# A change to a kernel

A Trainium2 kernel in raw Bass. Each change is traced through the code before it is run; then its result is given, and at the end why.

## The inputs

The reference program's inputs, by name, type and shape:

~~~text
x: float32 [2, 1024, 256]
ctx_768: float32 [2, 77, 192]
L0_attn_Wq: float32 [256, 256]
L0_attn_Wk: float32 [256, 256]
L0_attn_Wv: float32 [256, 256]
L0_attn_Wo: float32 [256, 256]
L0_attn_last_k_init: float32 [63, 16, 16]
L0_attn_last_v_init: float32 [63, 16, 16]
L0_xattn_w_q: float32 [256, 1024]
L0_xattn_w_k: float32 [192, 1024]
L0_xattn_w_v: float32 [192, 1024]
L0_xattn_w_out: float32 [1024, 256]
L0_xattn_b_out: float32 [256]
L0_ffn_shared_w1: float32 [256, 1024]
L0_ffn_shared_b1: float32 [1024]
L0_ffn_shared_w2: float32 [1024, 256]
L0_ffn_shared_b2: float32 [256]
L0_ffn_router_w: float32 [256, 8]
L0_ffn_router_b: float32 [8]
L0_ffn_exp_w1: float32 [8, 256, 1024]
L0_ffn_exp_b1: float32 [8, 1024]
L0_ffn_exp_w2: float32 [8, 1024, 256]
L0_ffn_exp_b2: float32 [8, 256]
~~~

## The kernel

This version passes the check below. Parts that the changes do not touch are left out, as marked.

~~~python
import numpy as np
import concourse.bass as bass
from concourse import mybir
from concourse.alu_op_type import AluOpType as ALU
ACT = mybir.ActivationFunctionType
AX = mybir.AxisListType
F32 = mybir.dt.float32
F32R = mybir.dt.float32r
BF16 = mybir.dt.bfloat16
I32 = mybir.dt.int32
U32 = mybir.dt.uint32
P = 128
# ... lines 13 to 17 left out
        self.nc, self.at, self.end = nc, start, end
    def place(self, name, shape, dtype):
        size = int(np.prod(shape[1:])) * (2 if dtype == BF16 else 4)
        t = self.nc.alloc_sbuf_tensor_at(name, shape, dtype, offset=self.at)
        self.at += (size + 63) // 64 * 64
        assert self.at <= self.end, (name, self.at, self.end)
        return t
# ... lines 25 to 35 left out
def decoder_layer(nc, x, ctx, wq, wk, wv, wo, last_k, last_v, xq, xk, xv, xo, xb,
                  sw1, sb1, sw2, sb2, rw, rb, ew1, eb1, ew2, eb2, out):
    B, L, D = x.shape
# ... lines 39 to 41 left out
    W1, H, DH = last_k.shape
    W = W1 + 1
    DC = D // P
    CK, CD = ctx.shape[1:]
    XA = xq.shape[1]
    XH = 16
    XD = XA // XH
# ... lines 49 to 52 left out
    E, _, FF = ew1.shape
    KF = FF // P
    BLOCKS = (2 * TOK) // P + 2 * E
    HG = 4
    PAIRS = H // 2
    HB = P // 2
# ... lines 59 to 67 left out
    ident = keep.place("ident", [P, P], F32)
    identb = keep.place("identb", [P, P], BF16)
    ones = keep.place("ones", [P, P], BF16)
    before = keep.place("before", [P, P], BF16)
# ... lines 72 to 85 left out
    GN = GT * P
    GROUPS = NT // GT
    FRONT = 4
    reg = Region(nc, r1, r3)
# ... lines 90 to 93 left out
    reg = Region(nc, r2, r3)
    Ah = reg.place("Ah", [P, B, DC, FL], F32R)
    Al = reg.place("Al", [P, B, DC, FL], F32R)
    VWh = reg.place("VWh", [P, B, FC, D], F32R)
    VWl = reg.place("VWl", [P, B, FC, D], F32R)
    reg = Region(nc, r3, top)
    WTh = reg.place("WTh", [P, DC, 3 * D], F32R)
# ... lines 101 to 119 stand in the diff
    prob = [reg.place(f"prob{i}", [P, 4, P], F32) for i in range(4)]
    pt = [reg.place(f"pt{i}", [P, 4, P], F32) for i in range(2)]
    den = reg.place("den", [P, 2, H], F32)
    rden = reg.place("rden", [P, 2, H], F32)
    oth = reg.place("oth", [P, 4, 2, HB], F32R)
    otl = reg.place("otl", [P, 4, 2, HB], F32R)
    reg = Region(nc, r1, r2)
# ... lines 127 to 132 left out
    lastk = reg.place("lastk", [W, H, DH], F32)
    reg = Region(nc, r3b, top)
    VZ = P + 2 * CK + P
    VB = reg.place("VB", [P, HP, B, VZ], F32)
    reg = Region(nc, r2, r3)
    xv_sb = reg.place("xv_sb", [P, 2, XA], F32)
    w4 = reg.place("w4", [P, 4, DC, D], F32)
    xq_sb = reg.place("xq_sb", [P, DC, XA], F32)
    wo_pad = reg.place("wo_pad", [P, DC, 2, 2, 4, 32], F32)
    reg = Region(nc, r3, top)
# ... lines 143 to 177 left out
    reg = Region(nc, r3c, top)
# ... lines 179 to 190 left out
    reg = Region(nc, r1 + 4 * WN + 8 * WN, r3)
    ya = reg.place("ya", [P, NT, D], F32)
    yb = reg.place("yb", [P, NT, D], F32)
    PQ = [nc.alloc_psum_tensor(f"PQ{i}", [P, 2, 512], F32) for i in range(4)]
    GT_SHIFTED = 2
    RT_COUNTED = 6 * NT - 2
    rank_ps, total_ps = PQ[3][:, 1, 512 - 2 * E:512 - E], PQ[3][:, 0, 512 - E:512]
    sems = {}
    def sem(name):
        sems[name] = nc.alloc_semaphore(name)
        return sems[name]
# ... lines 202 to 205 left out
        return pe.matmul(o, ll, rh, start=False, stop=stop)
    passed = sem("passed")
    def pass_waits(eng):
        eng.sem_inc(passed, 1)
    ld = {n: sem("ld_" + n) for n in ("x", "w4", "ctx", "last", "lastv", "xq", "xk", "xv", "xo",
# ... lines 211 to 223 stand in the diff
               "x2", "ln3", "xn3", "x3c", "x3T", "x3", "lg", "lgc", "wh", "wl", "b2",
               "sel", "rk", "dst")
    c = {n: sem("c_" + n) for n in c_names}
    rt, rt_act, rt_pe, rt_idx, rt_done = (sem(n) for n in ("rt", "rt_act", "rt_pe", "rt_idx", "rt_done"))
    gt, vw_biased = sem("gt"), sem("vw_biased")
    ld_raw, ld_raw_w1, ld_raw_w2 = sem("ld_raw"), sem("ld_raw_w1"), sem("ld_raw_w2")
    w_high, w1_split, w2_split = sem("w_high"), sem("w1_split"), sem("w2_split")
    zeroed, scattered, z_made = sem("zeroed"), sem("scattered"), sem("z_made")
    f_names = ("xT", "xh", "xl", "up", "add", "act", "hT", "hh", "hl", "dn", "y")
    f = {n: sem("f_" + n) for n in f_names}
    f_x, f_st = sem("f_x"), sem("f_st")
    h_names = ("xT", "xh", "xl", "up", "act", "hh", "hl", "dn", "y")
    h = {n: sem("h_" + n) for n in h_names}
    ld_b, ld_b_pool = sem("ld_b"), sem("ld_b_pool")
    g_y = [sem(f"g_y{t}") for t in range(NT)]
    g_add, g_done = sem("g_add"), sem("g_done")
    credited = [*a.values(), *c.values(), *f.values(), f_st]
    C = CREDIT
    block_ctx = nc.Block()
    block = block_ctx.__enter__()
    CH_WT, CH_WO, CH_CT, CH_KI, CH_WQ, CH_K, CH_V, CH_A, CH_VW = 0, 2, 3, 4, 5, 7, 9, 11, 19
# ... lines 245 to 250 left out
    def _(sp):
        for n, w in enumerate((wq, wk, wv, wo)):
            sp.dma_start(w4[:, n, :, :], w.rearrange("(c p) i -> p c i", p=P)).then_inc(ld["w4"], 16)
        sp.wait_ge(made_steps, 11)
        sp.dma_start(lastk[1:W, :, :], last_k).then_inc(ld["last"], 16)
        sp.dma_start(ctx_sb[:, :, :], ctx.rearrange("b k d -> k b d")).then_inc(ld["ctx"], 16)
        sp.dma_start(vinit[W + 1:P, :], last_v.rearrange("w h d -> w (h d)")).then_inc(ld["lastv"], 16)
# ... lines 258 to 269 left out
        def clear(t, n):
            sp.dma_start(slot_tiles[bass.ds(t, n)].rearrange("t p d -> p t d"),
                         zeros[:, :].unsqueeze(1).broadcast_to([P, n, D])).then_inc(zeroed, 16)
        with sp.Fori(0, NT) as t:
            sp.wait_ge(a["S"], C + t * 4)
            clear(t * E, E)
        clear(NT * E, 2)
        sp.wait_ge(a["x1"], C + NT)
        sp.dma_start(shared_b2[:, :], sb2.rearrange("(o n) -> o n", o=1).broadcast_to([P, D])).then_inc(ld["biases"], 16)
        sp.wait_ge(c["o"], C + NT)
        for e in range(2):
            sp.dma_start(b1_all[:, e, :], eb1[e].rearrange("(o n) -> o n", o=1).broadcast_to([P, FF])).then_inc(ld_b, 16)
            sp.dma_start(b2_all[:, e, :], eb2[e].rearrange("(o n) -> o n", o=1).broadcast_to([P, D])).then_inc(ld_b, 16)
# ... lines 283 to 287 left out
        def load_block(i):
            at = place_of(i)
            sp.dma_start(xf_sb[:, :], slot_tiles[bass.ds(at, 1)].rearrange("t p d -> p (t d)")).then_inc(f_x, 16)
        def store_block(i):
            at = place_of(i)
            sp.dma_start(slot_tiles[bass.ds(at, 1)].rearrange("t p d -> p (t d)"), y_sb[:, :]).then_inc(f_st, 16)
        load_block(0)
        sp.wait_ge(f["xT"], C + 1)
        load_block(1)
        sp.wait_ge(f["xT"], C + 2)
        load_block(2)
        with sp.Fori(1, total) as i:
            sp.wait_ge(f["xT"], C + i + 2)
# ... lines 301 to 323 left out
    def _(pool):
# ... lines 325 to 339 left out
        did(pool.memset(qs[:, :, :], 0.0))
        did(pool.memset(ks[:, :, :], 0.0))
        did(pool.memset(lastk[:, :, :], 0.0))
# ... lines 343 to 345 left out
        for m in (ident, identb):
# ... lines 347 to 350 left out
        for n, base in ((0, 0), (2, -HB)):
            own, prev = window[:, n, :, 0, :], window[:, n, :, 1, :]
            did(pool.affine_select(out=own, in_=own, compare_op=ALU.is_ge, fill=MASKED, base=base,
                                   pattern=[[0, 4], [-1, HB]], channel_multiplier=1))
            did(pool.affine_select(out=prev, in_=prev, compare_op=ALU.is_ge, fill=MASKED, base=-1 - base,
                                   pattern=[[0, 4], [1, HB]], channel_multiplier=-1))
        pool.wait_ge(made_steps, steps)
        did(pool.tensor_copy(window[HB:P, 0, :, :, :], window[HB:P, 2, :, :, :]))
        pool.wait_ge(made_steps, steps)
# ... lines 360 to 375 stand in the diff
        def self_attention(i, par, on, starts=0):
            def normalize(s):
                n, is_on, q = quad(i, par, on, s)
                if is_on:
                    pool.wait_ge(a["rq"], n + 1)
                    pool.tensor_tensor(prob[s][:, :, :], prob[s][:, :, :],
                                       rden[:, q, 4 * s:4 * s + 4].unsqueeze(2).broadcast_to([P, 4, P]), ALU.mult).then_inc(a["nrm"], 1)
            if on[2]:
                n, q = C + (i - 2) * 4 + 3, par
                pool.wait_ge(a["rq"], n + 1)
                pool.tensor_tensor(prob[3][:, :, :], prob[3][:, :, :],
                                   rden[:, q, 12:16].unsqueeze(2).broadcast_to([P, 4, P]), ALU.mult).then_inc(a["nrm"], 1)
            if on[0]:
                first = (starts or type(i) is int and i == 0) and not par
                pool.wait_ge(a["v"], C + i)
                pool.wait_ge(a["pv"], C + (i - 1) * 4 - 2)
                pool.wait_ge(a["ln"], C + i * 4 + (8 if on[3] else 4))
                if on[2]:
                    pool.wait_ge(a["nrm"], C + (i - 1) * 4)
                pass_waits(pool)
                pool.tensor_copy(V0[par][HB:P, :], (vinit if first else V1[1 - par])[HB:P, :]).then_inc(a["vp"], 1)
                pool.wait_ge(a["vp"], C + i + 1)
# ... lines 398 to 402 left out
            if on[0]:
                pool.wait_ge(a["v"], C + i + 1)
                if on[1]:
                    pool.wait_ge(a["nrm"], C + (i - 1) * 4 + 1)
                if on[4]:
                    pool.wait_ge(a["ln"], C + i * 4 + 12)
                pass_waits(pool)
                pool.tensor_copy(V0[par][0:HB, :], V1[par][0:HB, :]).then_inc(a["v0"], 1)
                pool.wait_ge(a["v0"], C + i + 1)
# ... lines 412 to 418 left out
        pool.wait_ge(a["x1"], C + NT)
# ... lines 420 to 425 left out
        def split_half(place, half, highs, done):
# ... lines 427 to 430 left out
            pool.tensor_tensor(low, raw[:, cols], high.bitcast(F32), ALU.subtract).then_inc(done, 1)
# ... lines 432 to 438 left out
        pool.wait_ge(a["x1"], C + NT)
        pool.wait_ge(ld_raw, 32)
        def cross(i, par, on):
            if on[3]:
                pool.wait_ge(c["rd"], C + i - 2)
                pr = prob2[1 - par][:, :, :]
                pool.tensor_tensor(pr, pr, den2[:, 1, :].unsqueeze(2).broadcast_to([P, XH, CK]), ALU.mult).then_inc(c["nrm"], 1)
            if on[1]:
# ... lines 447 to 451 left out
                pool.tensor_tensor(low, raw[:, part], high.bitcast(F32), ALU.subtract).then_inc(c["wl"], 1)
# ... lines 453 to 478 left out
        for e in range(E):
# ... lines 480 to 489 left out
            if e >= 2:
                pool.wait_ge(f["y"], gone + C)
                pass_waits(pool)
                pool.dma_start(b1_all[:, e % 2, :], eb1[e].rearrange("(o n) -> o n", o=1).broadcast_to([P, FF])).then_inc(ld_b_pool, 16)
                pool.dma_start(b2_all[:, e % 2, :], eb2[e].rearrange("(o n) -> o n", o=1).broadcast_to([P, D])).then_inc(ld_b_pool, 16)
# ... lines 495 to 509 left out
    BANKS = ((PQ[0][:, 0, :], 0, 6), (PQ[0][:, 1, :], 6, 12), (PQ[1][:, 0, :], 12, XH))
# ... lines 511 to 526 left out
    def _(pe):
        def begins(n):
            if n >= 4:
                pe.wait_ge(p_act, n - 3)
                pe.wait_ge(p_dve, n - 3)
            return PQ[n % 4]
        pe.wait_ge(made_steps, 14)
        pe.wait_ge(ld["w4"], 64)
        for ch in range(DC):
            ps = begins(CH_WT + ch)
            for n in range(3):
                for r in range(DC):
                    last = pe.transpose(ps[:, n // 2, n % 2 * D + r * P:n % 2 * D + (r + 1) * P],
                                        w4[:, n, r, ch * P:(ch + 1) * P], ident[:, :])
            last.then_inc(p_pe, 1)
        pe.wait_ge(wo_padded, 1)
        ps = begins(CH_WO)
        for g in range(HG):
            for r in range(DC):
                last = pe.transpose(ps[:, g // 2, g % 2 * D + r * P:g % 2 * D + (r + 1) * P],
                                    wo_pad[:, r, g // 2, g % 2, :, :].rearrange("p j k -> p (j k)"), ident[:, :])
        last.then_inc(p_pe, 1)
        pe.wait_ge(ld["ctx"], 16)
        ps = begins(CH_CT)
        for b in range(B):
# ... lines 552 to 563 stand in the diff
            ps = begins(CH_WQ + ch)
            for p in range(4):
                for r in range(DC):
                    last = pe.transpose(ps[:, p // 2, p % 2 * D + r * P:p % 2 * D + (r + 1) * P],
                                        xq_sb[:, r, (4 * ch + p) * P:(4 * ch + p + 1) * P], ident[:, :])
            last.then_inc(p_pe, 1)
        pe.wait_ge(p_act, CH_CT + 1)
        pe.wait_ge(p_dve, CH_CT + 1)
        for first, w_sb, s in ((CH_K, xk_sb, "xk"), (CH_V, xv_sb, "xv")):
            pe.wait_ge(ld[s], 32)
            for ch in range(2):
                ps = begins(first + ch)
                for p in range(4):
                    o = ps[:, p // 2, p % 2 * B * CK:(p % 2 + 1) * B * CK]
                    at = (4 * ch + p) * P
                    pe.matmul(o, w_sb[:, 0, at:at + P], cT[:, 0, :], start=True, stop=False)
                    last = pe.matmul(o, w_sb[0:CD - P, 1, at:at + P], cT[0:CD - P, 1, :], start=False, stop=True)
                last.then_inc(p_pe, 1)
        pe.wait_ge(p_act, CH_K + 2)
        pe.wait_ge(p_dve, CH_K + 2)
        for n in range(8):
            b, ch, half = n // 4, n // 2 % 2, n % 2
            ps = begins(CH_A + n)
            for p in range(4):
                last = pe.matmul(ps[:, p // 2, p % 2 * 2 * CK:(p % 2 + 1) * 2 * CK],
                                 wqT[:, 4 * half + p, ch * P:(ch + 1) * P], KB[:, b, 4 * half + p, :],
# ... lines 590 to 592 left out
        pe.wait_ge(p_act, CH_V + 2)
        pe.wait_ge(p_dve, CH_V + 2)
        for n, (b, c0) in enumerate(VW_CH):
            ps = begins(CH_VW + n)
            for ch in range(c0, min(c0 + 4, FC)):
                M = vw_rows(ch)
                o = ps[0:M, (ch - c0) // 2, (ch - c0) % 2 * D:((ch - c0) % 2 + 1) * D]
                over = [p for p in range(HP) if 2 * CK * p < ch * P + M and 2 * CK * (p + 1) > ch * P]
                for p in over:
                    at = P + ch * P - 2 * CK * p
                    last = pe.matmul(o, VB[:, p, b, at:at + M], xo_sb[:, p, :],
                                     start=p == over[0], stop=p == over[-1])
# ... lines 605 to 612 stand in the diff
                last = pe.transpose(self_qkv[:, 0, D + ch * P:D + (ch + 1) * P], xn[:, ch * P:(ch + 1) * P], ident[:, :])
            last.then_inc(a["xT"], 1)
        def projected(o, m):
            for ch in range(DC):
# ... lines 617 to 626 stand in the diff
                if not on[1]:
# ... lines 628 to 634 stand in the diff
                pe.wait_ge(a["exp"], n - 1)
                ps = self_s[:, s % 2, :]
# ... lines 637 to 646 stand in the diff
                if not (on[1] if s >= 0 else on[2]):
                    return
                s %= 4
                pe.wait_ge(a["nrm"], C + t * 4 + s + 1)
                pe.wait_ge(a[f"ev{s % 2}"], C + t * 2 + s // 2)
                for j in range(4):
                    last = pe.transpose(self_t[:, s % 2, j * P:(j + 1) * P], prob[s][:, j, :], ident[:, :])
                last.then_inc(a["tr"], 1)
            def output(s):
                t, q = (i - 1, 1 - par) if s >= 0 else (i - 2, par)
# ... lines 657 to 660 left out
                if s == 0:
                    pe.wait_ge(a["ol"], C + t)
                    pe.wait_ge(a["vp"], C + t + 1)
                    pe.wait_ge(a["v0"], C + t + 1)
                if s == 2:
# ... lines 666 to 679 stand in the diff
                pe.wait_ge(a["xh"], C + i + 1)
                pe.wait_ge(a["xl"], C + i + 1)
# ... lines 682 to 688 stand in the diff
            scores(1)
            output(-1)
# ... lines 691 to 703 stand in the diff
                pe.wait_ge(a["x1"], C + i - 2)
                for g in range(2):
                    for e in range(2):
                        last = split_product(pe, self_m, (oth[:, 2 * g + e, :, :].rearrange("p b n -> p (b n)"), otl[:, 2 * g + e, :, :].rearrange("p b n -> p (b n)")),
                                             (WOh[:, 2 * g + e, :], WOl[:, 2 * g + e, :]), g + e == 0, g + e == 2)
                last.then_inc(a["op"], 1)
# ... lines 710 to 720 stand in the diff
        sweep_self_attention(pe, self_attention)
        pe.wait_ge(a["x1"], C + NT)
        def cross(i, par, on):
            if on[2]:
                batch = bass.ds((i - 2) // TB, 1)
                pe.wait_ge(c["xh"], C + i - 1)
                pe.wait_ge(c["xl"], C + i - 1)
                for k, (ps, h0, h1) in enumerate(BANKS):
                    pe.wait_ge(c["exp"], C + (i - 3) * 3 + k + 1)
                    for ch in range(DC):
                        right = [m[:, batch, ch, h0 * CK:h1 * CK].rearrange("p b n -> p (b n)") for m in (Ah, Al)]
                        last = split_product(pe, ps[:, 0:(h1 - h0) * CK], (xt2h[:, ch, :], xt2l[:, ch, :]),
                                             right, ch == 0, ch == 1)
                    last.then_inc(c["S"], 1)
            if on[1]:
                pe.wait_ge(c["xn"], C + i)
                pe.wait_ge(c["xl"], C + i - 1)
                pe.wait_ge(c["x3"], C + i - 5)
                for ch in range(DC):
                    last = pe.transpose(cross_x[:, ch * P:(ch + 1) * P], xn2[:, ch * P:(ch + 1) * P], ident[:, :])
                last.then_inc(c["xT"], 1)
# ... lines 742 to 753 left out
            if on[5]:
                pe.wait_ge(c["xn3"], C + i - 4)
                if on[1]:
                    pe.wait_ge(c["xl"], C + i)
# ... lines 758 to 761 left out
            if on[3]:
                pe.wait_ge(c["nrm"], C + i - 2)
# ... lines 764 to 779 left out
            if on[6]:
# ... lines 781 to 785 left out
                pe.matmul(rank_ps, ones[:, :], cum[par][:, :], start=False, stop=True).then_inc(c["rk"], 1)
# ... lines 787 to 791 left out
        def group_transposes(g):
            pe.wait_ge(c["x3c"], C + NT)
            pe.wait_ge(h["xl"], g)
# ... lines 795 to 798 left out
            last.then_inc(h["xT"], 1)
        def group_up(g):
            pe.wait_ge(h["xl"], g + 1)
            for pair, bank in enumerate(pair_banks):
                for k in range(2):
                    for ch in range(DC):
                        at = ch * FF + (2 * pair + k) * P
# ... lines 806 to 822 left out
        def routed_up(e):
            place = 1 + e % 2
            for n in range(2):
                for ch in range(DC):
                    at = ch * FF + n * 512
# ... lines 828 to 830 left out
        def routed_transposes(i):
# ... lines 832 to 834 left out
            last.then_inc(f["xT"], 1)
        def routed_down(e, i):
# ... lines 837 to 839 left out
            for k in range(KF):
                at = DC * FF + k * D
# ... lines 842 to 863 left out
        for e in range(E):
            end = pe.value_load(ends[0:1, e:e + 1], min_val=2 * (e + 1), max_val=BLOCKS)
            pe.wait_ge(w1_split, e + 1)
            pe.wait_ge(f["xl"], C + begin + 1)
# ... lines 868 to 873 left out
            with pe.Fori(begin + 1, end) as i:
                pe.wait_ge(f["xl"], C + i + 1)
# ... lines 876 to 888 left out
    def _(act):
        def copy(o, i, scale=1.0):
            return nc.scalar.activation(o, i, ACT.Copy, scale=scale)
        act.dma_start(rw_sb[:, :, :], rw.rearrange("(c p) e -> p c e", p=P)).then_inc(ld["small"], 16)
        act.dma_start(rb_all[:, :], rb.rearrange("(o n) -> o n", o=1).broadcast_to([P, E])).then_inc(ld["small"], 16)
        act.dma_start(b_out[:, :], xb.rearrange("(o n) -> o n", o=1).broadcast_to([P, D])).then_inc(ld["small"], 16)
# ... lines 895 to 901 stand in the diff
        act.wait_ge(p_pe, CH_WO + 1)
        copy(WOh[:, :, :].rearrange("p (a g) n -> p a (g n)", a=2), PQ[CH_WO][:, :, :]).then_inc(p_act, 1)
# ... lines 904 to 910 stand in the diff
        act.wait_ge(kv_made, 2)
        for first in (CH_K, CH_V):
            for ch in range(2):
                act.wait_ge(p_pe, first + ch + 1)
                for q in range(2):
                    for r in range(2):
                        half = slice(r * XD, (r + 1) * XD)
                        src = PQ[(first + ch) % 4][half, 0, q * B * CK:(q + 1) * B * CK].rearrange("p (b k) -> p b k", b=B)
                        p = 4 * ch + q
                        if first == CH_K:
                            last = copy(KB[half, :, p, r * CK:(r + 1) * CK], src, XD ** -0.5)
                        else:
                            last = copy(VB[half, p, :, P + r * CK:P + (r + 1) * CK], src)
                last.then_inc(p_act, 1)
        for n in range(8):
            b, ch, half = n // 4, n // 2 % 2, n % 2
            act.wait_ge(p_pe, CH_A + n + 1)
            copy(Ah[:, b, ch, half * HALF:(half + 1) * HALF].rearrange("p (a n) -> p a n", a=2),
                 PQ[(CH_A + n) % 4][:, :, 0:HALF // 2]).then_inc(p_act, 1)
        for n, (b, c0) in enumerate(VW_CH):
            act.wait_ge(p_pe, CH_VW + n + 1)
            ps = PQ[(CH_VW + n) % 4]
            if c0 == 0:
                act.wait_ge(vw_biased, b + 1)
            if c0 + 4 <= FC:
                last = copy(VWh[:, b, c0:c0 + 4, :].rearrange("p (a c) d -> p a (c d)", a=2), ps[:, :, :])
            else:
                copy(VWh[:, b, c0, :], ps[:, 0, 0:D])
# ... lines 939 to 946 stand in the diff
            def exponentials(s):
                if not on[1]:
                    return
                n, _, q = quad(i, par, on, s)
                act.wait_ge(a["max"], n + 1)
                act.wait_ge(a["tr"], n - 3)
                for j in range(4):
                    u = 4 * s + j
                    last = nc.scalar.activation(prob[s][:, j, :], self_s[:, s % 2, j * P:(j + 1) * P], ACT.Exp,
                                                bias=negm[:, q, u:u + 1], accum_out=den[:, q, u:u + 1])
                last.then_inc(a["exp"], 1)
            def evicted(s):
                t = i - 1 if s >= 0 else i - 2
                if not (on[1] if s >= 0 else on[2]):
                    return
                n = C + t * 4 + s % 4
# ... lines 963 to 996 stand in the diff
        sweep_self_attention(act, self_attention)
        act.wait_ge(a["x1"], C + NT)
        def cross(i, par, on):
            if on[6]:
                act.wait_ge(c["xn3"], C + i - 5)
                copy(XN3[:, bass.ds(i - 6, 1), :].rearrange("p t d -> p (t d)"), XN3c[:, :]).then_inc(c["x3c"], 1)
# ... lines 1003 to 1005 left out
            for k, (ps, h0, h1) in enumerate(BANKS):
                if on[2]:
                    act.wait_ge(c["max"], C + (i - 2) * 3 + k + 1)
                    for h in range(h0, h1):
                        last = nc.scalar.activation(prob2[par][:, h, :], ps[:, (h - h0) * CK:(h - h0 + 1) * CK], ACT.Exp,
                                                    bias=negm2[:, h:h + 1], accum_out=den2[:, 0, h:h + 1])
                    last.then_inc(c["exp"], 1)
                if on[1] and k == 0:
                    act.wait_ge(c["xT"], C + i)
                    act.wait_ge(c["S"], C + (i - 1) * 3)
                    copy(xt2h[:, :, :], cross_x.rearrange("p (c n) -> p c n", c=DC)).then_inc(c["xh"], 1)
            if on[5]:
                act.wait_ge(c["x3T"], C + i - 4)
                copy(x3t[:, :, :], cross_x3.rearrange("p (c n) -> p c n", c=DC)).then_inc(c["x3"], 1)
# ... lines 1020 to 1030 left out
        def group(g):
            act.wait_ge(h["xT"], g + 1)
            copy(gxh[:, :, :].rearrange("p c n -> p (c n)"), group_x).then_inc(h["xh"], 1)
        def group_high(g, pair):
# ... lines 1035 to 1037 left out
            copy(hth[:, 2 * pair:2 * pair + 2, :].rearrange("p k n -> p (k n)"), pair_banks[pair]).then_inc(h["hh"], 1)
        def group_gelu(g):
            for pair, bank in enumerate(pair_banks):
                act.wait_ge(h["up"], 4 * g + pair + 1)
                for k in range(2):
                    half = bank[:, k * GN:(k + 1) * GN]
                    kf = 2 * pair + k
                    nc.scalar.activation(half, half, ACT.Gelu, bias=shared_b1[:, kf:kf + 1]).then_inc(h["act"], 1)
# ... lines 1046 to 1062 left out
        def routed_x(i):
            act.wait_ge(f["xT"], C + i + 1)
            copy(fxh[:, :, :], ffn_x.rearrange("p (c n) -> p c n", c=DC)).then_inc(f["xh"], 1)
        def routed(i):
# ... lines 1067 to 1069 left out
            for n in range(2):
                act.wait_ge(f["hT"], C + i * 2 + n + 1)
                copy(hth[:, 4 * n:4 * n + 4, 0:P], down_t[:, n, :].rearrange("p (a n) -> p a n", a=4)).then_inc(f["hh"], 1)
# ... lines 1073 to 1085 left out
    @block.vector
    def _(dve):
        def less_high(o, whole, high):
            return dve.tensor_tensor(o, whole, high.bitcast(F32), ALU.subtract)
        dve.memset(KB[:, :, :, :], 0.0).then_inc(kv_made, 1)
# ... lines 1091 to 1103 stand in the diff
        dve.wait_ge(p_act, CH_WO + 1)
        less_high(WOl[:, :, :].rearrange("p (a g) n -> p a (g n)", a=2), PQ[CH_WO][:, :, :],
                  WOh[:, :, :].rearrange("p (a g) n -> p a (g n)", a=2)).then_inc(p_dve, 1)
# ... lines 1107 to 1113 stand in the diff
        dve.wait_ge(kv_made, 2)
        for first in (CH_K, CH_V):
            for ch in range(2):
                dve.wait_ge(p_pe, first + ch + 1)
                for q in range(2):
                    for r in range(2):
                        half = slice(r * XD, (r + 1) * XD)
                        src = PQ[(first + ch) % 4][half, 1, q * B * CK:(q + 1) * B * CK].rearrange("p (b k) -> p b k", b=B)
                        p = 4 * ch + 2 + q
                        if first == CH_K:
                            last = dve.tensor_scalar(KB[half, :, p, r * CK:(r + 1) * CK], src, XD ** -0.5, None, ALU.mult)
                        else:
                            last = dve.tensor_copy(VB[half, p, :, P + r * CK:P + (r + 1) * CK], src)
                last.then_inc(p_dve, 1)
        for n in range(8):
            b, ch, half = n // 4, n // 2 % 2, n % 2
            cols = slice(half * HALF, (half + 1) * HALF)
            dve.wait_ge(p_act, CH_A + n + 1)
            less_high(Al[:, b, ch, cols].rearrange("p (a n) -> p a n", a=2), PQ[(CH_A + n) % 4][:, :, 0:HALF // 2],
                      Ah[:, b, ch, cols].rearrange("p (a n) -> p a n", a=2)).then_inc(p_dve, 1)
        for n, (b, c0) in enumerate(VW_CH):
            ps = PQ[(CH_VW + n) % 4]
            if c0 == 0:
                dve.wait_ge(ld["small"], 48)
                dve.wait_ge(p_pe, CH_VW + n + 1)
                dve.tensor_tensor(ps[0:CK, 0, 0:D], ps[0:CK, 0, 0:D], b_out[0:CK, :], ALU.add).then_inc(vw_biased, 1)
            dve.wait_ge(p_act, CH_VW + n + 1)
# ... lines 1141 to 1143 left out
            else:
                less_high(VWl[:, b, c0, :], ps[:, 0, 0:D], VWh[:, b, c0, :])
                last = less_high(VWl[0:FLAST, b, c0 + 1, :], ps[0:FLAST, 0, D:2 * D], VWh[0:FLAST, b, c0 + 1, :])
            last.then_inc(p_dve, 1)
        def layer_norm_steps(o, tile, st, s, free):
# ... lines 1149 to 1157 left out
            def normalized(t):
                dve.wait_ge(s, C + t * 4 + 4)
                dve.wait_ge(free, C + t)
                return dve.tensor_scalar(o, tile(t), st[:, 6:7], st[:, 8:9], ALU.subtract, ALU.mult)
            return moments, variance, normalized
        dve.wait_ge(p_pe, CHUNKS)
        dve.wait_ge(ld["x"], 16)
        moments, variance, normalized = layer_norm_steps(xn[:, :], tile_of, stats, a["ln"], a["xT"])
# ... lines 1166 to 1175 stand in the diff
        def x_low(t):
            dve.wait_ge(a["xh"], C + t + 1)
            less_high(xtl[:, :, :], self_qkv[:, 0, D:2 * D].rearrange("p (c n) -> p c n", c=DC), xth[:, :, :]).then_inc(a["xl"], 1)
        def self_attention(i, par, on, starts=0):
            def peaks(s):
                if not on[1]:
                    return
                n, _, q = quad(i, par, on, s)
                dve.wait_ge(a["S"], n + 1)
                dve.tensor_reduce(negm[:, q, 4 * s:4 * s + 4], self_s[:, s % 2, :].rearrange("p (j n) -> p j n", j=4),
                                  AX.X, ALU.max, negate=True).then_inc(a["max"], 1)
            def inverse_sums(s):
                t, q = (i - 1, 1 - par) if s >= 0 else (i - 2, par)
# ... lines 1189 to 1191 left out
                dve.wait_ge(a["exp"], C + t * 4 + s + 1)
                dve.reciprocal(rden[:, q, 4 * s:4 * s + 4], den[:, q, 4 * s:4 * s + 4]).then_inc(a["rq"], 1)
            def evicted(s):
                t = i - 1 if s >= 0 else i - 2
                if not (on[1] if s >= 0 else on[2]):
                    return
                n = C + t * 4 + s % 4
                dve.wait_ge(a["tr"], n + 1)
                dve.wait_ge(a["pv"], n - 1)
                dve.tensor_copy(pt[0][:, :, :].rearrange("p j n -> p (j n)"), self_t[:, 0, :]).then_inc(a["ev0"], 1)
            evicted(-2)
            peaks(0)
            inverse_sums(-1)
            if on[4]:
                ln_steps[0](i + 2)
# ... lines 1207 to 1222 stand in the diff
                dve.wait_ge(a["oh"], C + i - 1)
                less_high(otl[:, :, :, :].rearrange("p c b n -> p b c n"), self_o.rearrange("p (b c n) -> p b c n", b=2, c=4),
                          oth[:, :, :, :].rearrange("p c b n -> p b c n")).then_inc(a["ol"], 1)
            peaks(2)
# ... lines 1227 to 1234 stand in the diff
                xt = tile_of(i - 2)
                dve.tensor_tensor(xt, self_m, xt, ALU.add).then_inc(a["x1"], 1)
            if on[4]:
                ln_steps[2](i + 2)
            peaks(3)
# ... lines 1240 to 1249 stand in the diff
        sweep_self_attention(dve, self_attention)
        dve.wait_ge(a["x1"], C + NT)
        dve.wait_ge(ld["small"], 48)
        done = 0
        def route(ins):
            nonlocal done
            done += 1
            ins.then_inc(rt, 1)
            return done
        def cross(i, par, on):
            def low(k):
# ... lines 1261 to 1264 left out
                if k < 2:
                    last = less_high(ptl[:, c0:c1, :], cross_t[k].rearrange("p (a n) -> p a n", a=4), pth[:, c0:c1, :])
                else:
                    less_high(ptl[:, c0, :], cross_t[k][:, 0:P], pth[:, c0, :])
                    last = less_high(ptl[0:FLAST, c0 + 1, :], cross_t[k][0:FLAST, P:2 * P], pth[0:FLAST, c0 + 1, :])
                last.then_inc(c["pl"], 1)
            def peak(k):
                if not on[2]:
                    return
                ps, h0, h1 = BANKS[k]
                dve.wait_ge(c["exp"], C + (i - 3) * 3 + k + 1)
                dve.wait_ge(c["S"], C + (i - 2) * 3 + k + 1)
# ... lines 1277 to 1315 left out
            if on[1]:
                dve.wait_ge(c["xh"], C + i)
                less_high(xt2l[:, :, :], cross_x.rearrange("p (c n) -> p c n", c=DC), xt2h[:, :, :]).then_inc(c["xl"], 1)
# ... lines 1319 to 1332 left out
            if on[2]:
                dve.wait_ge(c["exp"], C + (i - 1) * 3)
                dve.wait_ge(c["nrm"], C + i - 2)
                dve.reciprocal(den2[:, 1, :], den2[:, 0, :]).then_inc(c["rd"], 1)
            if on[0]:
                normalized(i).then_inc(c["xn"], 1)
        moments, variance, normalized = layer_norm_steps(xn2[:, :], tile_of, stats2, c["ln"], c["xT"])
# ... lines 1340 to 1349 left out
        def gates_shifted():
            dve.tensor_tensor(shifted, logits[:, :, :], first.broadcast_to([P, NT, E]), ALU.subtract).then_inc(gt, 1)
            dve.tensor_tensor(p2[0][:, :, :], best[:, :, 0:2], first.broadcast_to([P, NT, 2]), ALU.subtract).then_inc(gt, 1)
# ... lines 1353 to 1386 left out
        def split_group(g):
            dve.wait_ge(h["xh"], g + 1)
            less_high(gxl[:, :, :].rearrange("p c n -> p (c n)"), group_x, gxh[:, :, :].rearrange("p c n -> p (c n)")).then_inc(h["xl"], 1)
# ... lines 1390 to 1411 left out
        def routed_split(i):
            dve.wait_ge(f["xh"], C + i + 1)
            less_high(fxl[:, :, :], ffn_x.rearrange("p (c n) -> p c n", c=DC), fxh[:, :, :]).then_inc(f["xl"], 1)
# ... lines 1415 to 1443 left out
        def combine(t):
            dve.wait_ge(g_y[t], 32)
            dve.scalar_tensor_tensor(X[:, t, :], ya[:, t, :], gate[:, t, 0:1], X[:, t, :], ALU.mult, ALU.add).then_inc(g_add, 1)
            dve.wait_ge(g_add, 2 * t + 1)
            dve.scalar_tensor_tensor(X[:, t, :], yb[:, t, :], gate[:, t, 1:2], X[:, t, :], ALU.mult, ALU.add).then_inc(g_add, 1)
# ... lines 1449 to 1487 left out
~~~

## The check

Each version is built for the chip and then run in the instruction-level simulator with its race detector on. The run must end, and the outputs must be finite and agree with the reference within bounds. A version can fail by a data race, a semaphore race, a deadlock, NaN or inf, wrong values, a read of memory that it has not written, or a refusal by the build. The simulator fills memory that was never written with NaN and refuses most reads of bytes that still belong to an earlier tile.

## Change 1, to the kernel above

~~~diff
--- before.py
+++ after.py
@@ -101,19 +101,19 @@
     WTl = reg.place("WTl", [P, DC, 3 * D], F32R)
     WOh = reg.place("WOh", [P, HG, D], F32R)
     WOl = reg.place("WOl", [P, HG, D], F32R)
-    kinit = reg.place("kinit", [P, PAIRS, W], F32R)
+    kinit = reg.place("kinit", [P, HG, W], F32)
     vinit = reg.place("vinit", [P, D], F32)
     window = reg.place("window", [P, 3, 4, 2, HB], BF16)
-    qs = reg.place("qs", [P, H, 64], F32)
-    ks = reg.place("ks", [P, H, 64], F32)
+    qs = reg.place("qs", [P, H, 32], F32)
+    ks = reg.place("ks", [P, H, 32], F32)
     r3b = reg.at
     xn = reg.place("xn", [P, D], F32)
     xth = reg.place("xth", [P, DC, P], F32R)
     xtl = reg.place("xtl", [P, DC, P], F32R)
     stats = reg.place("stats", [P, 16], F32)
     idle = Region(nc, r1 + 4 * WN, r2)
-    Q = [idle.place(f"Q{i}", [P, PAIRS, 2, 2, HB], F32R) for i in range(2)]
-    K = idle.place("K", [P, PAIRS, 4, HB], F32R)
+    Q = [idle.place(f"Q{i}", [P, HG, 2, HB], F32) for i in range(2)]
+    K = idle.place("K", [P, HG, 4, HB], F32)
     V0 = [reg.place(f"V0_{i}", [P, D], F32) for i in range(2)]
     V1 = [reg.place(f"V1_{i}", [P, D], F32) for i in range(2)]
     negm = reg.place("negm", [P, 2, H], F32)
@@ -211,13 +211,12 @@
                                       "small", "biases")}
     made = sem("made")
     made_steps = sem("made_steps")
-    v_made = sem("v_made")
     kv_made = sem("kv_made")
     p_pe, p_act, p_dve = sem("p_pe"), sem("p_act"), sem("p_dve")
     wo_padded = sem("wo_padded")
-    ks_hi, ks_lo, ks_dup = sem("ks_hi"), sem("ks_lo"), sem("ks_dup")
-    a_names = ("ln", "xn", "xT", "xh", "xl", "q", "kv", "hq", "lq", "hk", "lk", "v", "v0", "vp", "qT", "qE", "qO",
-               "kT", "kA", "kB", "S", "max", "exp", "rq", "nrm", "tr", "ev0", "ev1", "pv", "oh", "ol", "op", "x1")
+    ks_last = sem("ks_last")
+    a_names = ("ln", "xn", "xT", "xh", "xl", "q", "kv", "qs", "ks", "v", "v0", "vp", "qT", "qE",
+               "kT", "kE", "S", "max", "exp", "rq", "nrm", "tr", "ev0", "ev1", "pv", "oh", "ol", "op", "x1")
     a = {n: sem("a_" + n) for n in a_names}
     a_k0 = sem("a_k0")
     c_names = ("ln", "xn", "xT", "xh", "xl", "S", "max", "exp", "rd", "nrm", "pT", "ph", "pl", "o",
@@ -360,16 +359,10 @@
         for half in range(2):
             did(pool.tensor_copy(window[:, 1, :, half, :], window[:, 0, :, 1 - half, :]))
         pool.wait_ge(made_steps, steps)
-        pool.wait_ge(ks_hi, 1)
-        pool.tensor_copy(ks[0:W, :, 32:48], ks[0:W, :, 0:16]).then_inc(ks_dup, 1)
         pool.wait_ge(ld["lastv"], 16)
         pool.sem_inc(made, 1)
         pool.wait_ge(p_pe, CHUNKS)
         pool.wait_ge(p_act, CHUNKS)
-        pool.wait_ge(ks_dup, 1)
-        for i in range(2):
-            pool.memset(Q[i][HB:P, :, :, 0, :].bitcast(F32), 0.0).then_inc(made, 1)
-        pool.wait_ge(made, 3)
         def inverse_deviation(st, s, t):
             pool.wait_ge(s, C + t * 4 + 3)
             pool.tensor_tensor(st[:, 8:9], st[:, 7:8], minus_half[:, :], ALU.pow).then_inc(s, 1)
@@ -552,12 +545,11 @@
             pe.transpose(ps[:, 0, b * CK:(b + 1) * CK], ctx_sb[:, b, 0:P], ident[0:CK, 0:CK])
             last = pe.transpose(ps[0:CD - P, 1, b * CK:(b + 1) * CK], ctx_sb[:, b, P:CD], ident[0:CK, 0:CK])
         last.then_inc(p_pe, 1)
-        pe.wait_ge(ks_dup, 1)
-        pe.wait_ge(ks_lo, 1)
+        pe.wait_ge(ks_last, 1)
         ps = begins(CH_KI)
-        for p in range(H // 2):
-            last = pe.transpose(ps[:, p // 4, p % 4 * W:(p % 4 + 1) * W],
-                                ks[0:W, 2 * p:2 * p + 2, :].rearrange("p h k -> p (h k)"), ident[0:W, 0:W])
+        for p in range(HG):
+            last = pe.transpose(ps[:, p // 2, p % 2 * W:(p % 2 + 1) * W],
+                                ks[0:W, 4 * p:4 * p + 4, :].rearrange("p h k -> p (h k)"), ident[0:W, 0:W])
         last.then_inc(p_pe, 1)
         pe.wait_ge(ld["xq"], 16)
         for ch in range(2):
@@ -605,8 +597,7 @@
             last.then_inc(p_pe, 1)
         pe.wait_ge(p_act, CHUNKS)
         pe.wait_ge(p_dve, CHUNKS)
-        pe.wait_ge(made, 3)
-        pe.wait_ge(v_made, 2)
+        pe.wait_ge(made, 1)
         def turned(t):
             pe.wait_ge(a["xn"], C + t + 1)
             for ch in range(DC):
@@ -617,10 +608,10 @@
                 last = split_product(pe, o, (xth[:, ch, :], xtl[:, ch, :]),
                                      (WTh[:, ch, m * D:(m + 1) * D], WTl[:, ch, m * D:(m + 1) * D]), ch == 0, ch == 1)
             return last
-        def stacked(m, half, done):
-            for p in range(4):
-                last = pe.transpose(self_qkv[:, half, p * P:(p + 1) * P],
-                                    m[:, 8 * half + 2 * p:8 * half + 2 * p + 2, :].rearrange("p h k -> p (h k)"), ident[:, :])
+        def stacked(o, m, done):
+            for p in range(HG):
+                last = pe.transpose(o[:, p * P:(p + 1) * P],
+                                    m[:, 4 * p:4 * p + 4, :].rearrange("p h k -> p (h k)"), ident[:, :])
             last.then_inc(done, 1)
         def self_attention(i, par, on, starts=0):
             def scores(s):
@@ -628,7 +619,7 @@
                     return
                 n, _, q = quad(i, par, on, s)
                 if s == 0:
-                    for name in ("qE", "qO", "kA", "kB"):
+                    for name in ("qE", "kE"):
                         pe.wait_ge(a[name], C + i)
                     if starts and par:
                         pe.wait_ge(a_k0, starts + 1)
@@ -637,10 +628,11 @@
                 second, g = s // 2, s % 2
                 pe.matmul(ps, identb[:, :], window[:, second, :, :, :].rearrange("p j e n -> p (j e n)"), start=True, stop=False)
                 for j in range(4):
-                    p = 4 * g + j
-                    keys = K[:, p, q:q + 3:2, :] if second else K[:, p, q:4 - q:3 - 2 * q, :]
-                    last = pe.matmul(ps[:, j * P:(j + 1) * P], Q[q][:, p, second, :, :].rearrange("p e n -> p (e n)"), keys,
-                                     start=False, stop=j == 3)
+                    for e in range(2):
+                        r = (2 * g + e) * 32
+                        keys = K[r:r + 32, j, q:q + 3:2, :] if second else K[r:r + 32, j, q:4 - q:3 - 2 * q, :]
+                        last = pe.matmul(ps[e * HB:(e + 1) * HB, j * P:(j + 1) * P], Q[q][r:r + 32, j, second, :], keys,
+                                         start=False, stop=j == 3)
                 last.then_inc(a["S"], 1)
             def transposed(s):
                 t = i - 1 if s >= 0 else i - 2
@@ -666,14 +658,14 @@
                     pe.wait_ge(a["v"], C + t + 1)
                 values = (V1 if s >= 2 else V0)[q]
                 for j in range(4):
-                    p = 4 * (s % 2) + j
-                    last = pe.matmul(self_o[32 * j:32 * j + 32, s * P:(s + 1) * P], values[:, 32 * p:32 * p + 32],
+                    at = 64 * j + 32 * (s % 2)
+                    last = pe.matmul(self_o[32 * j:32 * j + 32, s * P:(s + 1) * P], values[:, at:at + 32],
                                      pt[s % 2][:, j, :], start=True, stop=True)
                 last.then_inc(a["pv"], 1)
             transposed(-2)
             scores(0)
             if on[0]:
-                pe.wait_ge(a["kA"], C + i)
+                pe.wait_ge(a["qE"], C + i)
             if on[3]:
                 turned(i + 1)
             if on[0]:
@@ -682,7 +674,7 @@
                 projected(self_qkv[:, 0, 0:D], 0).then_inc(a["q"], 1)
             output(-2)
             if on[0]:
-                pe.wait_ge(a["kB"], C + i)
+                pe.wait_ge(a["kE"], C + i)
                 projected(self_qkv[:, 1, 0:D], 1)
                 projected(self_qkv[:, 1, D:2 * D], 2).then_inc(a["kv"], 1)
             transposed(-1)
@@ -691,13 +683,13 @@
             transposed(0)
             scores(2)
             if on[0]:
-                pe.wait_ge(a["lq"], C + i + 1)
+                pe.wait_ge(a["qs"], C + i + 1)
                 if on[3]:
                     pe.wait_ge(a["xl"], C + i + 2)
-                stacked(qs, 0, a["qT"])
-                pe.wait_ge(a["lk"], C + i + 1)
+                stacked(self_qkv[:, 0, :], qs, a["qT"])
+                pe.wait_ge(a["ks"], C + i + 1)
                 pe.wait_ge(a["v"], C + i + 1)
-                stacked(qs, 1, a["qT"])
+                stacked(self_qkv[:, 1, :], ks, a["kT"])
             if on[2]:
                 pe.wait_ge(a["oh"], C + i - 1)
                 pe.wait_ge(a["ol"], C + i - 1)
@@ -710,11 +702,6 @@
             output(0)
             transposed(1)
             scores(3)
-            if on[0]:
-                pe.wait_ge(a["qE"], C + i + 1)
-                pe.wait_ge(a["qO"], C + i + 1)
-                stacked(ks, 0, a["kT"])
-                stacked(ks, 1, a["kT"])
             output(1)
         turned(0)
         pe.wait_ge(a_k0, 1)
@@ -895,7 +882,7 @@
         act.dma_start(shared_b1[:, :], sb1.rearrange("(k p) -> p k", p=P), allow_slow_non_contiguous=True).then_inc(ld["biases"], 16)
         act.wait_ge(made_steps, 14)
         act.wait_ge(ld["last"], 16)
-        copy(ks[0:W, :, 0:16].bitcast(F32R), lastk[:, :, :]).then_inc(ks_hi, 1)
+        copy(ks[0:W, :, 0:16], lastk[:, :, :]).then_inc(ks_last, 1)
         for ch in range(DC):
             act.wait_ge(p_pe, CH_WT + ch + 1)
             copy(WTh[:, ch, :], PQ[CH_WT + ch][:, :, :].rearrange("p a n -> p (a n)")[:, 0:3 * D]).then_inc(p_act, 1)
@@ -904,7 +891,7 @@
         act.wait_ge(p_pe, CH_CT + 1)
         copy(cT[:, 0, :], PQ[CH_CT % 4][:, 0, 0:B * CK]).then_inc(p_act, 1)
         act.wait_ge(p_pe, CH_KI + 1)
-        copy(kinit[:, 0:4, :], PQ[CH_KI % 4][:, 0, 0:4 * W].rearrange("p (a w) -> p a w", a=4)).then_inc(p_act, 1)
+        copy(kinit[:, 0:2, :], PQ[CH_KI % 4][:, 0, 0:2 * W].rearrange("p (a w) -> p a w", a=2)).then_inc(p_act, 1)
         for ch in range(2):
             act.wait_ge(p_pe, CH_WQ + ch + 1)
             copy(wqT[:, 4 * ch:4 * ch + 2, :], PQ[(CH_WQ + ch) % 4][:, 0, :].rearrange("p (a d) -> p a d", a=2)).then_inc(p_act, 1)
@@ -939,8 +926,7 @@
                 last = copy(VWh[0:FLAST, b, c0 + 1, :], ps[0:FLAST, 0, D:2 * D])
             last.then_inc(p_act, 1)
         act.wait_ge(p_pe, CHUNKS)
-        act.wait_ge(made, 3)
-        act.wait_ge(v_made, 2)
+        act.wait_ge(made, 1)
         def x_high(t):
             copy(xth[:, :, :], self_qkv[:, 0, D:2 * D].rearrange("p (c n) -> p c n", c=DC)).then_inc(a["xh"], 1)
         def self_attention(i, par, on, starts=0):
@@ -963,34 +949,25 @@
                 act.wait_ge(a["tr"], n + 1)
                 act.wait_ge(a["pv"], n - 1)
                 copy(pt[1][:, :, :].rearrange("p j n -> p (j n)"), self_t[:, 1, :]).then_inc(a["ev1"], 1)
-            def stack_high(o, half, scale, done):
-                src = self_qkv[:, half, 0:D].rearrange("p (h d) -> p h d", h=H)
-                copy(o.bitcast(F32R), src.unsqueeze(2).broadcast_to([P, H, 2, DH]), scale).then_inc(done, 1)
             exponentials(0)
             if on[0]:
                 act.wait_ge(a["q"], C + i + 1)
-                stack_high(qs[:, :, 0:32].rearrange("p h (c k) -> p h c k", c=2), 0, DH ** -0.5, a["hq"])
-                act.wait_ge(a["kv"], C + i + 1)
-                stack_high(ks[:, :, :].rearrange("p h (c k) -> p h c k", c=2)[:, :, :, 0:16], 1, 1.0, a["hk"])
+                copy(qs[:, :, 0:16], self_qkv[:, 0, 0:D].rearrange("p (h d) -> p h d", h=H), DH ** -0.5).then_inc(a["qs"], 1)
+            evicted(-1)
             if on[3]:
                 act.wait_ge(a["xT"], C + i + 2)
-                act.wait_ge(a["lq"], C + i + 1)
+                act.wait_ge(a["kv"], C + i + 1)
                 x_high(i + 1)
-            evicted(-1)
+            exponentials(1)
             if on[2]:
                 act.wait_ge(a["pv"], C + (i - 1) * 4)
                 act.wait_ge(a["op"], C + i - 2)
                 copy(oth[:, :, :, :].rearrange("p c b n -> p b c n"), self_o.rearrange("p (b c n) -> p b c n", b=2, c=4)).then_inc(a["oh"], 1)
-            exponentials(1)
             exponentials(2)
             if on[0]:
-                act.wait_ge(a["qT"], C + i * 2 + 2)
-                copy(Q[par][0:HB, :, :, 0, :].rearrange("p c b n -> p (c b) n"), self_qkv[0:HB, :, :].rearrange("p a (c n) -> p (a c) n", n=HB)).then_inc(a["qE"], 1)
+                act.wait_ge(a["qT"], C + i + 1)
+                copy(Q[par][:, :, :, :].rearrange("p c b n -> p (c b n)"), self_qkv[:, 0, :]).then_inc(a["qE"], 1)
             evicted(1)
-            if on[0]:
-                act.wait_ge(a["kT"], C + i * 2 + 1)
-                act.wait_ge(a["S"], C + (i - 1) * 4 + 2)
-                copy(K[:, 0:4, par:par + 3:2, :], self_qkv[:, 0, :].rearrange("p (c e n) -> p c e n", c=4, e=2)).then_inc(a["kA"], 1)
             exponentials(3)
         act.wait_ge(a["xT"], C + 1)
         x_high(0)
@@ -1091,13 +1068,11 @@
         dve.memset(VB[:, :, :, :], 0.0).then_inc(kv_made, 1)
         dve.wait_ge(ld["w4"], 64)
         dve.wait_ge(made_steps, 11)
-        heads = w4[:, 3, :, :].rearrange("p c (g j e d) -> p c g j e d", g=2, j=4, e=2)
+        heads = w4[:, 3, :, :].rearrange("p c (j g e d) -> p c g j e d", g=2, j=4, e=2)
         for g in range(2):
             for e in range(2):
                 last = dve.tensor_copy(wo_pad[:, :, g, e, :, 16 * e:16 * e + 16], heads[:, :, g, :, e, :])
         last.then_inc(wo_padded, 1)
-        dve.wait_ge(ks_hi, 1)
-        less_high(ks[0:W, :, 16:32], lastk[:, :, :], ks[0:W, :, 0:16]).then_inc(ks_lo, 1)
         for ch in range(DC):
             dve.wait_ge(p_act, CH_WT + ch + 1)
             less_high(WTl[:, ch, :], PQ[CH_WT + ch][:, :, :].rearrange("p a n -> p (a n)")[:, 0:3 * D], WTh[:, ch, :]).then_inc(p_dve, 1)
@@ -1107,7 +1082,7 @@
         dve.wait_ge(p_pe, CH_CT + 1)
         dve.tensor_copy(cT[0:CD - P, 1, :], PQ[CH_CT % 4][0:CD - P, 1, 0:B * CK]).then_inc(p_dve, 1)
         dve.wait_ge(p_pe, CH_KI + 1)
-        dve.tensor_copy(kinit[:, 4:8, :], PQ[CH_KI % 4][:, 1, 0:4 * W].rearrange("p (a w) -> p a w", a=4)).then_inc(p_dve, 1)
+        dve.tensor_copy(kinit[:, 2:4, :], PQ[CH_KI % 4][:, 1, 0:2 * W].rearrange("p (a w) -> p a w", a=2)).then_inc(p_dve, 1)
         for ch in range(2):
             dve.wait_ge(p_pe, CH_WQ + ch + 1)
             dve.tensor_copy(wqT[:, 4 * ch + 2:4 * ch + 4, :], PQ[(CH_WQ + ch) % 4][:, 1, :].rearrange("p (a d) -> p a d", a=2)).then_inc(p_dve, 1)
@@ -1166,10 +1141,7 @@
         ln_steps = moments, variance, lambda t: normalized(t).then_inc(a["xn"], 1)
         moments(0)
         variance(0)
-        for i in range(2):
-            dve.memset(Q[i][0:HB, :, :, 1, :].bitcast(F32), 0.0).then_inc(v_made, 1)
-        dve.wait_ge(made, 3)
-        dve.wait_ge(v_made, 2)
+        dve.wait_ge(made, 1)
         ln_steps[2](0)
         moments(1)
         variance(1)
@@ -1207,16 +1179,12 @@
                 ln_steps[1](i + 2)
             inverse_sums(0)
             if on[0]:
-                dve.wait_ge(a["hq"], C + i + 1)
-                dve.scalar_tensor_tensor(qs[:, :, 32:48], self_qkv[:, 0, 0:D].rearrange("p (h d) -> p h d", h=H), DH ** -0.5,
-                                         qs[:, :, 0:16], ALU.mult, ALU.subtract).then_inc(a["lq"], 1)
-                dve.wait_ge(a["hk"], C + i + 1)
-                less_high(ks[:, :, 16:32], self_qkv[:, 1, 0:D].rearrange("p (h d) -> p h d", h=H), ks[:, :, 0:16]).then_inc(a["lk"], 1)
+                dve.wait_ge(a["kv"], C + i + 1)
+                dve.tensor_copy(ks[:, :, 0:16], self_qkv[:, 1, 0:D].rearrange("p (h d) -> p h d", h=H)).then_inc(a["ks"], 1)
             if on[3]:
                 x_low(i + 1)
             peaks(1)
             if on[0]:
-                dve.wait_ge(a["kv"], C + i + 1)
                 dve.wait_ge(a["pv"], C + (i - 1) * 4)
                 dve.tensor_copy(V1[par][:, :], self_qkv[:, 1, D:2 * D]).then_inc(a["v"], 1)
             if on[2]:
@@ -1227,8 +1195,9 @@
             inverse_sums(1)
             evicted(0)
             if on[0]:
-                dve.wait_ge(a["qT"], C + i * 2 + 2)
-                dve.tensor_copy(Q[par][HB:P, :, :, 1, :].rearrange("p c b n -> p (c b) n"), self_qkv[HB:P, :, :].rearrange("p a (c n) -> p (a c) n", n=HB)).then_inc(a["qO"], 1)
+                dve.wait_ge(a["kT"], C + i + 1)
+                dve.wait_ge(a["S"], C + (i - 1) * 4 + 2)
+                dve.tensor_copy(K[:, :, par:par + 3:2, :], self_qkv[:, 1, :].rearrange("p (c e n) -> p c e n", c=4, e=2)).then_inc(a["kE"], 1)
             inverse_sums(2)
             if on[2]:
                 dve.wait_ge(a["op"], C + i - 1)
@@ -1240,10 +1209,6 @@
             if starts and not par:
                 dve.wait_ge(a["S"], C + i * 4)
                 dve.tensor_copy(K[:, :, 3, :], kinit[:, :, :]).then_inc(a_k0, 1)
-            if on[0]:
-                dve.wait_ge(a["kT"], C + i * 2 + 2)
-                dve.wait_ge(a["S"], C + (i - 1) * 4 + 2)
-                dve.tensor_copy(K[:, 4:8, par:par + 3:2, :], self_qkv[:, 1, :].rearrange("p (c e n) -> p c e n", c=4, e=2)).then_inc(a["kB"], 1)
         ln_steps[2](1)
         x_low(0)
         dve.tensor_copy(K[:, :, 3, :], kinit[:, :, :]).then_inc(a_k0, 1)
~~~

### Trace

1. Inventory.
- Placement: `kinit` [P,4,W] F32, `qs`/`ks` [P,16,32], `Q` [P,4,2,64] F32, `K` [P,4,4,64] F32. All shrink.
- Semaphores: `v_made`, `ks_hi/lo/dup`, hq/lq/hk/lk, qO and kA/kB go. `ks_last`, qs, ks and kE come.
- Pool: the `ks` duplicate and the Q memsets go; `made` ends at 1.
- PE: KI transposes, `stacked`, `scores` (K=32, M=64), `output` columns, and the moved `ks` stacking.
- ACT: `ks` seed, `kinit` half, `qs` copy, order of `x_high`/`evicted`, whole `Q` copy.
- DVE: `wo_pad` order, `kinit` half, `ks` copy, whole `K` copy, memsets removed.

2. Head mapping. `stacked` transposes `m[:, 4*p:4*p+4, :]`, 4*32 = 128 columns, so head 4p+h lies in rows 32h..32h+31, columns p*128 onward. The copy to `Q[par]` covers 4*2*64 = 512 columns. `scores` takes r = (2g+e)*32 and index j, which is head 4j+2g+e. The keys use the same r and j. In `output`, `at = 64*j + 32*(s % 2)` = 16*(4j+2g), the two heads e=0,1. `heads` now splits `(j g e d)`, again 4j+2g+e. For j=3, g=1, e=1: head 15, r=96, value columns 224..255. All agree. `negm`, `den` and `rden` are indexed by 4s+j with (e,n) on partitions, as is `prob`. Closed.

3. Do the rows beyond the 16 values hold defined data? `pool.memset(qs[:, :, :], 0.0)` and the one for `ks` clear everything; later writes touch only `0:16`. PE waits `made_steps` 14 before any transpose, as ACT does before its `ks` write. Rows 16..31 of each group are therefore transposed zeros. The full `Q` copy writes all partitions, so the removed memsets leave no hole.

4. `kinit`. Four transposes go to `ps[:, p//2, p%2*W...]`: p=0,1 in bank 0, p=2,3 in bank 1. ACT copies 2*W columns to `0:2` and DVE 2*W to `2:4`. The seed `copy(ks[0:W, :, 0:16], lastk)` follows `ld["last"]` 16 and increments `ks_last`, on which PE waits. `K[:, :, 3, :]` takes [P,4,W], and the DVE reaches it after waits through `p_act` of the VW chunks and `p_pe` CHUNKS. Closed.

5. Operand legality in `scores`. Stationary is [32,64] F32 starting at 0, 32, 64 or 96; moving is [32,2,64] F32 on the same partitions; the output is partitions 0..63 or 64..127, 128 columns. The Trainium skill (TensorE, row/col tiling) allows tile positions on 32 strips given by the operand starts. Both operands are F32. The slices for second=0 are slots {0,3} (q=0) and {1,2} (q=1); for second=1, {0,2} and {1,3}.

6. Do two row tiles collide in one PSUM bank? e=0 uses row tile 64g and e=1 uses 64g+32, into the same bank with no wait. The Trainium skill's PSUM page quotes the vendor against different row tiles using one bank at once, and measures the error for one bank × quadrant. Here e=0 always writes quadrants 0-1 and e=1 always quadrants 2-3, from different column tiles too. Within a quadrant every j uses the same row tile. The identity matmul spans all rows, so it conflicts with each row group and matmuls complete in order. By the measured rule there is no collision; by the quoted wording a bank-level checker could object. A residual risk remains.

7. Accumulation bits. The `identb` matmul has start=True over 512 columns and 128 partitions, and so sets every bit. The eight following matmuls have start=False and each adds once to its own 64 partitions × 128 columns. stop comes at j=3 for e=0 and again for e=1, in disjoint quadrants. No second start clears a partial. Closed.

8. Bank 0 of `self_qkv`, middle trip i=5. PE waits `qE` C+5 (tile 4's Q read done), then writes the turned tile 6 in D:2D and q of tile 5 in 0:D, incrementing q. ACT waits q C+6 and copies `qs`. `x_high` waits xT C+7 and kv C+6; kv follows q on PE, so no PE write to bank 0 is in flight, and `xth` has been read by all projections of tile 5. DVE `x_low` waits xh C+7. PE stacks `qs` only after qs C+6 and xl C+7. ACT then waits qT C+6. Was dropping lq safe? DVE no longer reads the q columns, so yes.

9. Bank 1. PE waits kE C+5, projects k and v, increments kv. DVE waits kv C+6, copies `ks`, then `V1`; the latter's own kv wait was removed, but it stands after the former on the same queue. ACT no longer reads bank 1. PE waits ks C+6 and v C+6, then stacks `ks`; DVE waits kT C+6 and copies `K`. PE never overlaps a reader.

10. Reuse. `qs`: ACT's next write follows q C+7, issued after qE C+6, itself after qT C+6. `ks`: kv C+7 follows kE C+6, after kT C+6. `Q[par]`: qT is incremented by PE after the previous trip's scores(3), and matmuls complete in order. `K`: tile 6 (par 0) writes slots 0,2; tile 5's s=0,1 read slots {1,2}, and `a["S"], C + (i - 1) * 4 + 2` covers them; s=2,3 read {1,3}, untouched. Slot 3 for a new start waits S C+i*4, after scores(3). Next trip's scores(0) waits qE and kE at C+i, and qT, kT now step once a tile, matching C+i+1.

11. Deadlock in trip i. ACT `evicted(-1)` before `x_high` needs tr of transposed(-1), which PE issues after kv and before needing xl. DVE `x_low` needs xh; ACT gets there without exp(1). exp(1) needs peaks(1), which DVE reaches after `x_low`, and S1 precedes PE's qs wait. PE output(-1) needs ev1, given before `x_high`. `oh` needs pv from output(-1); DVE's ol follows. DVE peaks(2) needs scores(2), before the stacking. K copy needs kT, whose waits (qs, xl, ks, v) are already met. transposed(1) needs rq 1, which DVE computes before the K copy. ACT's Q copy needs qT, then `evicted(1)` needs tr 1, then exp(3) needs peaks(3). PE output(1) needs ev1, ahead of exp(3). No cycle. At i=0 the waits at C+0 are met by the credits; on the draining trips on[0] is false, skipping qs, ks, Q and K together.

12. `made` at 1 no longer implies Pool's wait for `p_act`. Does the early K write need that? DVE itself waited `p_act` for every VW chunk and `p_pe` CHUNKS before writing `xn` or `K`; ACT has `p_pe` CHUNKS and writes `xth` only after xT, which PE issues after both counts. PE waits both counts directly. `lastk` is read by ACT before those counts. Closed.

13. `V1[1-par]` is read by Pool for vp while DVE rewrites it next trip. DVE waits pv C+i*4 there, which needs Pool's normalization of s=3, queued after Pool's own `pool.wait_ge(a["vp"], C + i + 1)`. This does not use the removed lq/kB edges. Closed.

14. Weighing. No fault was found in mapping, initialization, ordering or counts. The riskiest new access is the pair of row tiles (e=0, e=1) writing one bank; `ps[e * HB:(e + 1) * HB, ...]` keeps them in separate quadrants. Numerically, plain F32 replaces the high/low split, so accuracy should not drop. The forecast is that the version passes, with the remaining doubt on the row-tiled matmul and on lines left out.

Verdict before the run: it passes the check (chance of passing: 84 in 100).

### Result

The version passed the check. It also gave the right result on a Trainium2 chip.

## Why change 1 passed

A near version deadlocked:

~~~text
DeadlockException: Deadlock detected!
simulate(): machine quiescent with 8 timeline(s) still parked — deadlock:
  The program has branches, so an instruction said to be still to come may never run.
  Core 0: ACT is stuck at I-6611 (EventSemaphore, just before kernel.py:878): made (Sem112) is 1 and must be >= 3. Everything found on this core that adds to it has run; PL I-458 (EventSemaphore, just before kernel.py:368) is the last in program order.
[cut]
~~~

From that version to this one:

~~~diff
--- before.py
+++ after.py
@@ -927,5 +927,4 @@
             last.then_inc(p_act, 1)
         act.wait_ge(p_pe, CHUNKS)
-        act.wait_ge(made, 3)
         act.wait_ge(made, 1)
         def x_high(t):
@@ -1196,4 +1195,8 @@
             inverse_sums(1)
             evicted(0)
+            if on[0]:
+                dve.wait_ge(a["kT"], C + i + 1)
+                dve.wait_ge(a["S"], C + (i - 1) * 4 + 2)
+                dve.tensor_copy(K[:, :, par:par + 3:2, :], self_qkv[:, 1, :].rearrange("p (c e n) -> p c e n", c=4, e=2)).then_inc(a["kE"], 1)
             inverse_sums(2)
             if on[2]:
@@ -1207,8 +1210,4 @@
                 dve.wait_ge(a["S"], C + i * 4)
                 dve.tensor_copy(K[:, :, 3, :], kinit[:, :, :]).then_inc(a_k0, 1)
-            if on[0]:
-                dve.wait_ge(a["kT"], C + i + 1)
-                dve.wait_ge(a["S"], C + (i - 1) * 4 + 2)
-                dve.tensor_copy(K[:, :, par:par + 3:2, :], self_qkv[:, 1, :].rearrange("p (c e n) -> p c e n", c=4, e=2)).then_inc(a["kE"], 1)
         ln_steps[2](1)
         x_low(0)
~~~

The rule, from the code: a `wait_ge` ends only if the increments present can reach its number. The place most easily broken is `made`. Before the change Pool raised it three times: `pool.sem_inc(made, 1)` and `.then_inc(made, 1)` on the memsets of `Q[0]` and `Q[1]`. That fed every `wait_ge(made, 3)`. The change deletes both memsets, so the total is 1, and PE, ACT and DVE now each wait for 1.

The near version kept `act.wait_ge(made, 3)` above `act.wait_ge(made, 1)`. Its message says that ACT is stuck, `made` "is 1 and must be >= 3", and that everything adding to it has run. Hunk 1 removes that line. The other two hunks move the `K` copy ahead of `inverse_sums(2)`; the printed part of the message names nothing there, and the move alone is not run.

Dropping the memsets is sound because `copy(Q[par][:, :, :, :]...` writes all 128 partitions and 512 columns. The row tiles in `scores` stay apart because `ps[e * HB:(e + 1) * HB, ...]` gives each `e` its own two quadrants, the PSUM page's measured unit of collision. The vendor wording quoted there is per bank and stricter; this kernel gave the right result on the chip.

The trace in hindsight. The forecast was right. Steps 6 to 11 carried it: row tiles in separate quadrants, bits set once, reuse and cycles traced. 

The weak place is `made`. Step 1 notes that it ends at 1 and step 12 asks what that value implies, but no step sets the total of 1 beside the three remaining `wait_ge(made, 1)`, the check that separates this version from the near one.

Step 3 relies on made_steps 14 covering the `qs` and `ks` memsets, whose numbering rests partly on left-out lines. In step 11, the claim that `output(1)` needs ev1 rests on left-out waits. Step 14's accuracy remark was a guess; the check shows only that the outputs stay within the bounds for its inputs, not that accuracy did not drop. The row-tile doubt of step 6 is settled for this kernel by the chip run.

To carry over. When a change removes instructions that carry `then_inc`, recount the increments left on that semaphore and compare the total with every remaining wait on each engine, set-up waits before the loops included.
